# A change to a kernel

A Trainium2 kernel in Tile. Each change is traced through the code before it is run; then its result is given, and at the end why.

## The inputs

From the reference program:

~~~python
kernel_name = 'mk_conv_preact_d2_conv_nhwc128_a2a4be'
~~~

The reference program's inputs, by name, type and shape:

~~~text
x: float32 [1, 256, 256, 128]
L0_conv_ln_scale: float32 [128]
L0_conv_ln_bias: float32 [128]
L0_conv_Wq: float32 [128, 128]
L0_conv_Wk: float32 [128, 128]
L0_conv_Wv: float32 [128, 128]
L0_conv_Wb: float32 [128, 4]
L0_conv_Wg: float32 [128, 128]
L0_conv_Wo: float32 [128, 128]
L1_conv_w_in: float32 [512, 128]
L1_conv_conv_w: float32 [256, 1, 3, 3]
L1_conv_conv_b: float32 [256]
L1_conv_x_proj_w: float32 [4, 40, 256]
L1_conv_dt_w: float32 [4, 256, 8]
L1_conv_dt_b: float32 [4, 256]
L1_conv_A_logs: float32 [1024, 16]
L1_conv_Ds: float32 [1024]
L1_conv_ln_w: float32 [256]
L1_conv_ln_b: float32 [256]
L1_conv_w_out: float32 [128, 256]
~~~

## The kernel

This version passes the check below. Parts that the changes do not touch are left out, as marked.

~~~python
import math
from contextlib import ExitStack
import numpy as np
import concourse.bass as bass
import concourse.tile as tile
from concourse import mybir
from concourse._compat import with_exitstack
F32 = mybir.dt.float32
AF = mybir.ActivationFunctionType
ALU = mybir.AluOpType
AX = mybir.AxisListType
PSUM = bass.MemoryType.PSUM
ds = bass.ds
P = 128
N = 256
NT = N * N
C = 128
H, HD = 4, 32
DI = 256
NH = DI // P
DS = 16
DR = 8
KD = 4
RC = DR + DS
T = 512
BLK = 2048
NB = NT // BLK
SPB = BLK // T
EPS = 1e-5
def bcast(ap, axis, shape):
    return ap.unsqueeze(axis).to_broadcast(shape)
class Consts:
    pass
def load_consts(tc, pool, io):
    nc = tc.nc
    c = Consts()
    c.ident = pool.tile([P, P], F32, name="ident")
    nc.sync.dma_start(out=c.ident, in_=io["c_ident"])
    c.group = pool.tile([P, P], F32, name="group")
    nc.sync.dma_start(out=c.group, in_=io["c_group"])
    c.eps = pool.tile([P, 1], F32, name="eps")
    nc.vector.memset(c.eps, EPS)
    c.gn1 = pool.tile([P, 2], F32, name="gn1")
    c.gn2 = pool.tile([P, 2], F32, name="gn2")
    return c
def finish_group_stats(tc, pool, psum, c, stats, gn):
    nc = tc.nc
    mv = pool.tile([P, 2], F32, name="mv")
    nc.vector.bn_aggr(mv, stats)
    ps = psum.tile([P, 2], F32, name="gps")
    nc.tensor.matmul(ps[:, 0:1], c.group, mv[:, 0:1], start=True, stop=True)
    nc.vector.tensor_copy(gn[:, 0:1], ps[:, 0:1])
    d = pool.tile([P, 1], F32, name="d")
    nc.vector.tensor_tensor(d, mv[:, 0:1], gn[:, 0:1], ALU.subtract)
    t = pool.tile([P, 1], F32, name="t")
    nc.vector.scalar_tensor_tensor(t, d, d, mv[:, 1:2], ALU.mult, ALU.add)
    ps2 = psum.tile([P, 2], F32, name="gps")
    nc.tensor.matmul(ps2[:, 0:1], c.group, t, start=True, stop=True)
    sd = pool.tile([P, 1], F32, name="sd")
    nc.scalar.activation(sd, ps2[:, 0:1], AF.Sqrt, bias=c.eps)
    nc.vector.reciprocal(gn[:, 1:2], sd)
def group_stats(tc, io, c):
    nc = tc.nc
    x = io["x"].rearrange("b h w c -> (b h w) c")
    with tc.tile_pool(name="a_sb", bufs=3) as sb, tc.tile_pool(name="a_st", bufs=1) as one, tc.tile_pool(
        name="a_ps", bufs=3, space=PSUM
    ) as psum, tc.tile_pool(name="a_ps1", bufs=1, space=PSUM) as psum1:
        stats = one.tile([P, NT // T, 6], F32, name="stats")
        for b in range(NB):
            xb = sb.tile([P, BLK // P, C], F32, name="xb")
            nc.sync.dma_start(out=xb, in_=x[b * BLK : (b + 1) * BLK, :].rearrange("(j p) c -> p j c", p=P))
            xt = sb.tile([P, BLK], F32, name="xt")
            for s in range(SPB):
                ps = psum.tile([P, T], F32, name="ps")
# ... lines 75 to 80 left out
def pair_norm(tc, io, c):
    nc = tc.nc
    with tc.tile_pool(name="b_w", bufs=1) as wp, tc.tile_pool(name="b_io", bufs=3) as iop, tc.tile_pool(
        name="b_sb", bufs=3
    ) as sb, tc.tile_pool(name="b_cen", bufs=4, space=PSUM) as pcen, tc.tile_pool(
        name="b_ps", bufs=2, space=PSUM
    ) as psum:
        center = wp.tile([P, P], F32, name="center")
        nc.sync.dma_start(out=center, in_=io["c_center"])
        mean = wp.tile([P, P], F32, name="mean")
        nc.sync.dma_start(out=mean, in_=io["c_mean"])
        wb = wp.tile([P, H], F32, name="wb")
        nc.sync.dma_start(out=wb, in_=io["Wb"])
        lns = wp.tile([P, 2], F32, name="lns")
# ... lines 95 to 97 left out
        off = psum.tile([P, T], F32, name="var")
        nc.tensor.matmul(off[:, 0:1], center, c.gn1[:, 0:1], start=True, stop=True)
        cb = wp.tile([P, 1], F32, name="cb")
# ... lines 101 to 103 left out
        def load(b):
            if b < NB:
                xts[b] = iop.tile([P, BLK], F32, name="xt")
                nc.sync.dma_start(out=xts[b], in_=io["xT"][:, b * BLK : (b + 1) * BLK])
        def part(i):
            return i // SPB, slice(i % SPB * T, (i % SPB + 1) * T)
        def centered(i):
            b, cs = part(i)
            if i % SPB == 0:
                load(b + 2)
            cens[i] = pcen.tile([P, T], F32, name="cen")
            nc.tensor.matmul(cens[i], center, xts[b][:, cs], start=True, stop=True)
            sqs[i] = sb.tile([P, T], F32, name="sq")
            nc.scalar.activation(sqs[i], cens[i], AF.Square, bias=cb)
        def deviation(i):
            var = psum.tile([P, T], F32, name="var")
            nc.tensor.matmul(var, mean, sqs.pop(i), start=True, stop=True)
            rs = rss[i] = sb.tile([P, T], F32, name="rs")
            nc.scalar.activation(rs, var, AF.Ln, bias=c.eps)
            nc.scalar.activation(rs, rs, AF.Exp, scale=-0.5)
        def scaled(i):
            b, cs = part(i)
            if i % SPB == 0:
                zns[b] = iop.tile([P, BLK], F32, name="zn")
                bis[b] = iop.tile([H, BLK], F32, name="bi")
            zr = sb.tile([P, T], F32, name="zr")
            nc.vector.scalar_tensor_tensor(zr, cens.pop(i), cb, rss.pop(i), ALU.add, ALU.mult)
            nc.gpsimd.tensor_scalar(zns[b][:, cs], zr, lns[:, 0:1], lns[:, 1:2], ALU.mult, ALU.add)
        def biased(i):
            b, cs = part(i)
            pb = psum.tile([P, T], F32, name="pb")
            nc.tensor.matmul(pb[0:H, :], wb, zns[b][:, cs], start=True, stop=True)
            nc.vector.tensor_copy(bis[b][:, cs], pb[0:H, :])
            if i % SPB == SPB - 1:
                nc.sync.dma_start(out=io["znT"][:, b * BLK : (b + 1) * BLK], in_=zns.pop(b))
                nc.sync.dma_start(out=io["bias"][:, b * BLK : (b + 1) * BLK], in_=bis.pop(b))
# ... lines 140 to 148 left out
def attention(tc, io, c):
    nc = tc.nc
    NJ = N // P
    GB = 4
    RB = BLK // N
    with tc.tile_pool(name="c_w", bufs=1) as wp, tc.tile_pool(name="c_io", bufs=2) as iop, tc.tile_pool(
        name="c_sb", bufs=2
    ) as sb, tc.tile_pool(name="c_a", bufs=4) as ap, tc.tile_pool(
        name="c_pj", bufs=1, space=PSUM
    ) as pj, tc.tile_pool(name="c_sc", bufs=2, space=PSUM) as pscore, tc.tile_pool(
        name="c_tp", bufs=2, space=PSUM
    ) as ptr, tc.tile_pool(name="c_o", bufs=1, space=PSUM) as po:
        w = {}
        for name in ("Wq", "Wk", "Wv", "Wg", "Wo"):
            w[name] = wp.tile([P, P], F32, name=name)
            nc.sync.dma_start(out=w[name], in_=io[name])
        bias = wp.tile([P, NJ, H, N], F32, name="bias")
# ... lines 166 to 171 left out
        with tc.For_i(0, NB // GB, 1, name="rows") as it:
            zts, xts, gates, x1s, sts, qkvs, ats, gos, ans = {}, {}, {}, {}, {}, {}, {}, {}, {}
            def block(g):
                zts[g] = iop.tile([P, BLK], F32, name="zt")
                nc.sync.dma_start(out=zts[g], in_=io["znT"][:, ds(it * (GB * BLK) + g * BLK, BLK)])
                xts[g] = iop.tile([P, BLK], F32, name="xt")
                nc.sync.dma_start(out=xts[g], in_=io["xT"][:, ds(it * (GB * BLK) + g * BLK, BLK)])
                gates[g] = iop.tile([P, BLK], F32, name="gate")
                for s in range(SPB):
                    cs = slice(s * T, (s + 1) * T)
                    pg = pj.tile([P, T], F32, name="pj")
                    nc.tensor.matmul(pg, w["Wg"], zts[g][:, cs], start=True, stop=True)
                    nc.scalar.activation(gates[g][:, cs], pg, AF.Sigmoid)
                x1s[g] = iop.tile([P, BLK], F32, name="x1")
                sts[g] = iop.tile([P, SPB, 6], F32, name="st")
            def project(g, s):
                zt = zts[g]
                cs = slice(s * T, (s + 1) * T)
                pq = pj.tile([P, T], F32, name="pj")
                nc.tensor.matmul(pq, w["Wq"], zt[:, cs], start=True, stop=True)
                qs = sb.tile([P, T], F32, name="qs")
                nc.scalar.activation(qs, pq, AF.Copy, scale=1.0 / math.sqrt(HD))
                pk = pj.tile([P, T], F32, name="pj")
                nc.tensor.matmul(pk, w["Wk"], zt[:, cs], start=True, stop=True)
                kt = sb.tile([P, T], F32, name="kt")
                nc.vector.tensor_copy(kt, pk)
                pv = pj.tile([P, T // P, P], F32, name="pj")
                for m in range(T // P):
                    nc.tensor.matmul(
                        pv[:, m, :], zt[:, s * T + m * P : s * T + (m + 1) * P], w["Wv"], start=True, stop=True
                    )
                v = sb.tile([P, T // P, P], F32, name="v")
                nc.vector.tensor_copy(v, pv)
                qkvs[g, s] = qs, kt, v
            def scores(g, s, r):
                qs, kt, _ = qkvs[g, s]
                sc = [ap.tile([P, H, N], F32, name="sc") for _ in range(NJ)]
                nm = [ap.tile([P, H], F32, name="nm") for _ in range(NJ)]
                for hh in range(H // 2):
                    ps = pscore.tile([P, 2, T], F32, name="ps")
# ... lines 212 to 235 left out
                for jt in range(NJ):
                    ex = ap.tile([P, H, N], F32, name="ex")
                    sm = ap.tile([P, H], F32, name="sm")
# ... lines 239 to 247 left out
                    rs = ap.tile([P, H], F32, name="rs")
                    nc.vector.reciprocal(rs, sm)
                    an = ap.tile([P, H, N], F32, name="an")
                    nc.gpsimd.tensor_tensor(an, ex, bcast(rs, 2, [P, H, N]), ALU.mult)
                    ans[g, s, r].append(an)
            def turn(g, s, r):
                at = sb.tile([P, H, NJ, N], F32, name="at")
                for jt, an in enumerate(ans.pop((g, s, r))):
                    for hh in range(H // 2):
                        tp = ptr.tile([P, 2, NJ, P], F32, name="tp")
# ... lines 258 to 268 left out
            def values(at, go, g, s, r):
                v = qkvs[g, s][2]
                pso = po.tile([P, N], F32, name="pso")
                for h in range(H):
                    hs = slice(h * HD, (h + 1) * HD)
                    for k in range(NJ):
                        nc.tensor.matmul(
                            pso[hs, :], v[:, r * NJ + k, hs], at[:, h, k, :], start=(k == 0), stop=(k == NJ - 1)
                        )
                g0 = s * T + r * N
                nc.vector.tensor_tensor(go[:, r * N : (r + 1) * N], pso, gates[g][:, g0 : g0 + N], ALU.mult)
            def residual(go, g, s):
                cs = slice(s * T, (s + 1) * T)
                pw = pj.tile([P, T], F32, name="pj")
                nc.tensor.matmul(pw, w["Wo"], go, start=True, stop=True)
                nc.vector.tensor_tensor(x1s[g][:, cs], pw, xts[g][:, cs], ALU.add)
                nc.vector.bn_stats(sts[g][:, s, :], x1s[g][:, cs])
            rows = [(g, s, r) for g in range(GB) for s in range(SPB) for r in range(T // N)]
            def begin(g, s, r):
                if s == 0 and r == 0:
                    block(g)
                if r == 0:
                    project(g, s)
                scores(g, s, r)
            begin(*rows[0])
            for n, (g, s, r) in enumerate(rows):
                if n + 1 < len(rows):
                    begin(*rows[n + 1])
                if r == 0:
                    gos[g, s] = sb.tile([P, T], F32, name="go")
                at = turn(g, s, r)
                values(at, gos[g, s], g, s, r)
                if r == T // N - 1:
                    residual(gos.pop((g, s)), g, s)
                    if s == SPB - 1:
                        nc.sync.dma_start(out=io["x1T"][:, ds(it * (GB * BLK) + g * BLK, BLK)], in_=x1s[g])
                        nc.sync.dma_start(
                            out=io["stats2"][:, ds(it * (GB * SPB * 6) + g * SPB * 6, SPB * 6)],
                            in_=sts[g].rearrange("p a b -> p (a b)"),
                        )
    with tc.tile_pool(name="c_st", bufs=1) as one, tc.tile_pool(name="c_ps", bufs=1, space=PSUM) as psum1:
        stats = one.tile([P, NT // T * 6], F32, name="stats")
        nc.sync.dma_start(out=stats, in_=io["stats2"])
        finish_group_stats(tc, one, psum1, c, stats, c.gn2)
def conv(tc, io, c):
    nc = tc.nc
    R = 8
    RT = R * N
    QJ = T // P
    corners = (0, 2, 6, 8)
    others = (1, 3, 4, 5, 7)
    with tc.tile_pool(name="d_w", bufs=1) as wp, tc.tile_pool(name="d_in", bufs=2) as inp, tc.tile_pool(
        name="d_sb", bufs=2
    ) as sb, tc.tile_pool(name="d_out", bufs=2) as op, tc.tile_pool(name="d_ps", bufs=3, space=PSUM) as psum, tc.tile_pool(
        name="d_pd", bufs=1, space=PSUM
    ) as pdp:
        win = wp.tile([P, DI], F32, name="win")
        nc.sync.dma_start(out=win, in_=io["w_inT"][:, 0:DI])
        w4 = wp.tile([P, 4, DI], F32, name="w4")
        for x, t in enumerate(corners):
            nc.sync.dma_start(out=w4[:, x, :], in_=io["conv_wT"][t].partition_broadcast(P))
        nc.vector.tensor_tensor(w4, w4, bcast(win, 1, [P, 4, DI]), ALU.mult)
        cw = wp.tile([P, 9, NH], F32, name="cw")
        nc.sync.dma_start(out=cw, in_=io["conv_wT"].rearrange("t (h p) -> p t h", p=P))
        cb = wp.tile([P, NH], F32, name="cb")
        nc.sync.dma_start(out=cb, in_=io["conv_b"].rearrange("(h p) -> p h", p=P))
        xpc = wp.tile([P, NH, KD * RC], F32, name="xpc")
        nc.sync.dma_start(out=xpc, in_=io["x_proj_c"].rearrange("(h p) r -> p h r", p=P))
        xpb = wp.tile([P, NH, KD * DS], F32, name="xpb")
        nc.sync.dma_start(out=xpb, in_=io["x_proj_b"].rearrange("(h p) r -> p h r", p=P))
        dsk = wp.tile([P, KD, DI], F32, name="dsk")
        nc.sync.dma_start(out=dsk.rearrange("p k d -> p (k d)"), in_=io["Ds"].partition_broadcast(P))
        sk = wp.tile([P, DI], F32, name="sk")
        nc.vector.tensor_reduce(sk, dsk.rearrange("p k d -> p d k"), AX.X, ALU.add)
        for b in range(N // R):
            toks = slice(b * RT, (b + 1) * RT)
            lo, hi = max(b * R - 1, 0), min(b * R + R + 1, N)
            off = lo - (b * R - 1)
            raw = inp.tile([P, R + 2, N], F32, name="raw")
            rows = hi - lo
            nc.sync.dma_start(
                out=raw[:, off : off + rows, :].rearrange("p r w -> p (r w)"), in_=io["x1T"][:, lo * N : hi * N]
            )
            pad = inp.tile([P, R + 2, N + 2], F32, name="pad")
            nc.gpsimd.memset(pad[:, :, 0:1], 0.0)
            nc.gpsimd.memset(pad[:, :, N + 1 : N + 2], 0.0)
            if off:
                nc.gpsimd.memset(pad[:, 0, :], 0.0)
            if off + rows < R + 2:
                nc.gpsimd.memset(pad[:, R + 1, :], 0.0)
            nc.vector.tensor_scalar(
                pad[:, off : off + rows, 1 : N + 1],
                raw[:, off : off + rows, :],
                c.gn2[:, 0:1],
                c.gn2[:, 1:2],
                ALU.subtract,
                ALU.mult,
            )
            rr = T // N
            xi = inp.tile([P, NH, R + 2, N + 2], F32, name="xi")
            nc.gpsimd.memset(xi[:, :, :, 0:1], 0.0)
            nc.gpsimd.memset(xi[:, :, :, N + 1 : N + 2], 0.0)
            for r in range(0, R + 2, rr):
                for h in range(NH):
                    rows = min(rr, R + 2 - r)
                    pi = psum.tile([P, T], F32, name="ps").rearrange("p (r w) -> p r w", w=N)[:, 0:rows, :]
                    nc.tensor.matmul(
                        pi, win[:, h * P : (h + 1) * P], pad[:, r : r + rows, 1 : N + 1], start=True, stop=True
                    )
                    nc.scalar.copy(xi[:, h, r : r + rows, 1 : N + 1], pi)
            xk = op.tile([P, RT // P, DI], F32, name="xk")
            y0 = op.tile([P, RT // P, DI], F32, name="y0")
            bk = op.tile([P, KD, RT // P, DS], F32, name="bk")
            dc = op.tile([P, RT], F32, name="dc")
            for q in range(RT // T):
                qs = slice(q * QJ, (q + 1) * QJ)
                xc = sb.tile([P, NH, T], F32, name="xc")
                for h in range(NH):
                    ps = psum.tile([P, T], F32, name="ps")
                    for x, t in enumerate(corners):
                        dy, dx = divmod(t, 3)
                        nc.tensor.matmul(
                            ps.rearrange("p (r w) -> p r w", w=N),
                            w4[:, x, h * P : (h + 1) * P],
                            pad[:, q * rr + dy : q * rr + dy + rr, dx : dx + N],
                            start=(x == 0),
                            stop=(x == len(corners) - 1),
                        )
                    acc = sb.tile([P, T], F32, name="acc")
                    for x, t in enumerate(others):
                        dy, dx = divmod(t, 3)
                        nc.vector.scalar_tensor_tensor(
                            acc.rearrange("p (r w) -> p r w", w=N),
                            xi[:, h, q * rr + dy : q * rr + dy + rr, dx : dx + N],
                            cw[:, t, h : h + 1],
                            (acc if x else ps).rearrange("p (r w) -> p r w", w=N),
                            ALU.mult,
                            ALU.add,
                        )
                    sg = sb.tile([P, T], F32, name="sg")
                    nc.scalar.activation(sg, acc, AF.Sigmoid, bias=cb[:, h : h + 1])
                    nc.vector.scalar_tensor_tensor(xc[:, h, :], acc, cb[:, h : h + 1], sg, ALU.add, ALU.mult)
                pd = pdp.tile([P, T], F32, name="pd")
                for h in range(NH):
                    nc.tensor.matmul(
                        pd[0 : KD * RC, :], xpc[:, h, :], xc[:, h, :], start=(h == 0), stop=(h == NH - 1)
                    )
                nc.scalar.copy(dc[0 : KD * RC, q * T : (q + 1) * T], pd[0 : KD * RC, :])
                pb = pdp.tile([P, QJ, KD * DS], F32, name="pb")
                for j in range(QJ):
                    for h in range(NH):
                        nc.tensor.matmul(
                            pb[:, j, :], xc[:, h, j * P : (j + 1) * P], xpb[:, h, :], start=(h == 0), stop=(h == NH - 1)
                        )
                nc.vector.tensor_copy(bk[:, :, qs, :].rearrange("p k j n -> p j k n"), pb.rearrange("p j (k n) -> p j k n", n=DS))
                pt = pdp.tile([P, QJ, DI], F32, name="pt")
                for j in range(QJ):
                    for h in range(NH):
                        nc.tensor.transpose(pt[:, j, h * P : (h + 1) * P], xc[:, h, j * P : (j + 1) * P], c.ident)
                nc.scalar.copy(xk[:, qs, :], pt)
                nc.vector.tensor_tensor(y0[:, qs, :], pt, bcast(sk, 1, [P, QJ, DI]), ALU.mult)
            nc.scalar.dma_start(out=io["xk"][toks, :].rearrange("(j p) c -> p j c", p=P), in_=xk)
            nc.scalar.dma_start(out=io["y"][toks, :].rearrange("(j p) c -> p j c", p=P), in_=y0)
            nc.scalar.dma_start(out=io["dc1"][:, toks], in_=dc[0 : KD // 2 * RC, :])
            nc.scalar.dma_start(out=io["dc0"][:, toks], in_=dc[KD // 2 * RC : KD * RC, :])
            for k in range(KD):
                nc.scalar.dma_start(out=io["bk"][k, toks, :].rearrange("(j p) n -> p j n", p=P), in_=bk[:, k])
def swap(tc, io, src, dst):
    nc = tc.nc
    B = 128
    Q = 16
    PR = KD // 2 * RC
    s = io[src].rearrange("p (i h w) -> i p h w", h=B, w=N)
    d = io[dst].rearrange("p (w i h) -> i p w h", i=N // B, h=B)
    with tc.tile_pool(name=f"s_{dst}", bufs=1) as sb:
        for j in range(N // B):
            a = sb.tile([P, B, B], F32, name="a")
            for i in range(N // B):
                for q in range(0, B, B // 4):
                    nc.sync.dma_start(
                        out=a[i * PR : (i + 1) * PR, q : q + B // 4, :],
                        in_=s[i, :, q : q + B // 4, j * B : (j + 1) * B],
                    )
            o = sb.tile([P, B, B], F32, name="o")
            for n, q in enumerate(range(0, B, Q)):
                to, of = o[0 : N // B * PR, q : q + Q, :], a[0 : N // B * PR, :, q : q + Q].rearrange("p h w -> p w h")
                if n % 2:
                    nc.scalar.copy(to, of)
                else:
                    nc.vector.tensor_copy(to, of)
                for i in range(N // B):
                    nc.scalar.dma_start(
                        out=d[i, :, j * B + q : j * B + q + Q, :], in_=o[i * PR : (i + 1) * PR, q : q + Q, :]
                    )
def turned(nc, c, out, in_, start, stop):
    nc.tensor.matmul(out, in_, c.ident, is_transpose=True, start=start, stop=stop, skip_group_check=True)
def scans(tc, io, c):
    nc = tc.nc
    TB = 1024
    NJ = TB // P
    LAG = 3
    HS = 6
    DA = 6
    LOOP = 18 if N == 256 else 6
    PB = T // DI
    with tc.tile_pool(name="e_w", bufs=1) as wp, tc.tile_pool(name="e_1", bufs=1) as sb1, tc.tile_pool(
        name="e_2", bufs=2
    ) as sb2, tc.tile_pool(name="e_ps", bufs=1, space=PSUM) as psum:
        dtw = wp.tile([P, KD, DI], F32, name="dtw")
        nc.sync.dma_start(out=dtw[0:DR], in_=io["dt_wT"])
        nc.sync.dma_start(out=dtw[DR : DR + 1].rearrange("o k d -> o (k d)"), in_=io["dt_b"].rearrange("(o k) d -> o (k d)", o=1))
        A = wp.tile([P, KD * NH, DS], F32, name="A")
# ... lines 481 to 483 left out
        state = wp.tile([P, DS, NH], F32, name="state")
        def ring(name, n, shape, pool=wp):
            return [pool.tile(shape, F32, name=f"{name}{i}") for i in range(n)]
        DJ = NJ // 2
# ... lines 488 to 502 left out
        def mm():
            count[0] += 1
            return mms[count[0] % 2]
        class Scan:
            def __init__(self, x, k):
                self.x, self.k = x, k
                self.across = k % 2 == 1
                self.back = k >= 2
                rows = io["dcT" if self.across else "dc0"][self.back * RC : (self.back + 1) * RC, :]
                self.dt, self.C = rows[0:DR], rows[DR:RC]
        class Block:
            def __init__(self, S, b, it=0):
                self.S, self.b, self.it = S, b, it
                self.n = S.x * (NT // TB) + b
                self.delta, self.dxt, self.bt = (r[b % 2] for r in (deltas, dxts, bts))
                self.y, self.xk, self.dt = ybs[0], xks[0], dts[0]
                self.pieces = None
                self.free, self.started = set(), set()
            def where(self, unit=1):
                n = TB // unit
                if self.S.back:
                    return ds((NT - TB * (self.b + 1)) // unit - self.it * (LOOP * n), n)
                return ds(self.b * n + self.it * (LOOP * n), n)
            def rows(self, of):
                if not self.S.across:
                    return of[self.where(), :].rearrange("(j p) c -> p j c", p=P)
                of = of.rearrange("(g p w) c -> p g w c", p=P, w=N)
                return of[:, :, self.where(N), :].rearrange("p g w c -> p g (w c)")
            def slot(self, j):
                G, W = N // P, TB // N
                return (j % G) * W + j // G if self.S.across else j
            def as_rows(self, tile):
                return tile.rearrange("p (g w) c -> p g (w c)", g=N // P) if self.S.across else tile
            def in_order(self, tile, i, n):
                G, W = N // P, TB // N
                if self.S.across:
                    return tile.rearrange("p (g w) c -> p w g c", g=G)[:, i * W // n : (i + 1) * W // n]
                return tile[:, i * NJ // n : (i + 1) * NJ // n, :].rearrange("p (w g) c -> p w g c", g=G)
            def load(self):
                nc.sync.dma_start(out=self.dt[0:DR, :], in_=self.S.dt[:, self.where()])
            def load_tokens(self):
                nc.sync.dma_start(out=self.as_rows(self.bt), in_=self.rows(io["bk"][self.S.k]))
                nc.sync.dma_start(out=self.as_rows(self.xk), in_=self.rows(io["xk"]))
            def advance(self, now, after):
                if self.pieces is None:
                    self.pieces = begin(self)
                while self.pieces and self.pieces[0][:2] <= (now, after):
                    _, _, f, *args = self.pieces.pop(0)
                    f(*args)
        def begin(B):
            k = B.S.k
            B.pu, B.e = {}, None
            def rate(h):
                if B.e is None:
                    B.e = sb1.tile([P, NH, TB], F32, name="e")
                pu = B.pu[h] = mm()
                for q in range(0, TB, T):
                    nc.tensor.matmul(
                        pu[:, q : q + T],
                        dtw[0 : DR + 1, k, h * P : (h + 1) * P],
                        B.dt[0 : DR + 1, q : q + T],
                        start=True,
                        stop=True,
                    )
            def size(h):
                nc.scalar.activation(B.e[:, h, :], B.pu[h], AF.Abs)
            def exp():
                nc.scalar.activation(B.e, B.e, AF.Exp, scale=-1.0)
            def log():
                B.lw = sb1.tile([P, NH, TB], F32, name="lw")
                nc.scalar.activation(B.lw, B.e, AF.Ln, bias=1.0)
            def one_plus():
                B.w = sb1.tile([P, NH, TB], F32, name="w")
                nc.scalar.activation(B.w, B.e, AF.Identity, bias=1.0)
            def rest():
                nc.scalar.activation(B.w, B.w, AF.Identity, scale=-1.0, bias=1.0)
            def less(h):
                nc.gpsimd.tensor_tensor(B.lw[:, h, :], B.lw[:, h, :], B.w[:, h, :], ALU.add)
            def log1p(h):
                nc.gpsimd.tensor_tensor(B.lw[:, h, :], B.lw[:, h, :], B.e[:, h, :], ALU.add)
            def softplus(h):
                nc.vector.scalar_tensor_tensor(B.delta[:, h, :], B.pu[h], 0.0, B.lw[:, h, :], ALU.max, ALU.add)
            def turn_rate(i):
                B.pt = mm().rearrange("p (j d) -> p j d", d=DI)
                for j in range(NJ // 2):
                    for h in range(NH):
                        at = (i * NJ // 2 + j) * P
                        nc.tensor.transpose(B.pt[:, j, h * P : (h + 1) * P], B.delta[:, h, at : at + P], c.ident)
            def times_x(i):
                G = N // P
                nc.vector.tensor_tensor(
                    B.dxt[:, i * NJ // 2 : (i + 1) * NJ // 2, :].rearrange("p (w g) c -> p w g c", g=G),
                    B.pt.rearrange("p (w g) c -> p w g c", g=G),
                    B.in_order(B.xk, i, 2),
                    ALU.mult,
                )
# ... lines 599 to 620 left out
        def fetch(B, m):
            nc.sync.dma_start(out=ccs[m % 4], in_=B.S.C[m : m + 1, B.where()].partition_broadcast(P))
        def scale(B, m, h):
            dg, bu = dgs[m % 4], bus[m % 4]
            for j in range(h * DJ // 2, (h + 1) * DJ // 2):
                nc.scalar.activation(dg[:, j, :], c.ident, AF.Copy, scale=B.bt[:, B.slot(j), m : m + 1])
                at = B.slot(DJ + j)
                nc.scalar.activation(bu[:, j, :], B.dxt[:, DJ + j, :], AF.Copy, scale=B.bt[:, at, m : m + 1])
        def decay(B, m, h):
            da = das[((B.n * DS + m) * NH + h) % DA]
            nc.scalar.activation(da, B.delta[:, h, :], AF.Exp, scale=A[:, B.S.k * NH + h, m : m + 1])
        def turn(B, m, h):
            d1 = B.d1 = mm()
            dg, bu = dgs[m % 4], bus[m % 4]
            hc = slice(h * P, (h + 1) * P)
            for j in range(DJ):
                nc.tensor.matmul(d1[:, j * P : (j + 1) * P], B.dxt[:, j, hc], dg[:, j, :], start=True, stop=True)
            for j in range(DJ, NJ):
                nc.tensor.transpose(d1[:, j * P : (j + 1) * P], bu[:, j - DJ, hc], c.ident)
            d1s.append(d1)
        d1s = []
        def recur(B, m, h):
            hs = hss[(B.n * DS + m) % HS]
            o, d0, d1 = hs[:, h, :], das[((B.n * DS + m) * NH + h) % DA], d1s.pop(0)
            if B.S.back:
                o, d0, d1 = o[:, ::-1], d0[:, ::-1], d1[:, ::-1]
            nc.vector.tensor_tensor_scan(o, d0, d1, state[:, m, h : h + 1], ALU.mult, ALU.add)
            last = 0 if B.S.back else TB - 1
            nc.vector.tensor_copy(state[:, m, h : h + 1], hs[:, h, last : last + 1])
            nc.gpsimd.tensor_tensor(hs[:, h, :], hs[:, h, :], ccs[m % 4], ALU.mult)
        waiting = []
        def collect(B, m, h, j):
            g, r = divmod(B.slot(j), PB)
            first = m == 0 and h == 0 and g not in B.started
            turned(
                nc,
                c,
                pys[g][:, r, h * P : (h + 1) * P],
                hss[(B.n * DS + m) % HS][:, h, j * P : (j + 1) * P],
                first,
                m == DS - 1,
            )
            B.started.add(g)
        def collect_some(most):
            for x in list(waiting):
                if most == 0:
                    break
                B, _, _, j = x
                if B.slot(j) // PB in B.free:
                    waiting.remove(x)
                    collect(*x)
                    most -= 1
        def evict(B, after, part):
            n = NJ // PB // 2
            for g in range(part * n, (part + 1) * n):
                to = B.y[:, g * PB : (g + 1) * PB, :]
                nc.vector.tensor_tensor(to, to, pys[g], ALU.add)
                if after:
                    after.free.add(g)
            if part == 1:
                nc.sync.dma_start(out=B.rows(io["y"]), in_=B.as_rows(B.y))
        U = NH * DS
        share = {6: 0, 7: 8, 8: 0, 18: 3, 20: 3, 22: 5, 24: 5}
        def body(blocks, before, after):
# ... lines 685 to 690 left out
            def at(u):
                x, s = divmod(u, U)
                return (at_hand[x], *divmod(s, NH)) if x in at_hand else None
            def do(f, u):
                if at(u):
                    f(*at(u))
# ... lines 697 to 709 left out
            for x, B in enumerate(blocks):
                nxt = at_hand.get(x + 1)
                for s in range(U):
# ... lines 713 to 724 left out
                    if at(u - LAG * NH):
                        waiting.extend((*at(u - LAG * NH), j) for j in range(NJ))
                    collect_some(len(waiting) if s == LAG * NH - 1 else share.get(s, 10))
                    if x - 1 in at_hand and s in (6, 8):
                        evict(at_hand[x - 1], B, (s - 6) // 2)
# ... lines 730 to 737 left out
            if not after:
                waiting.extend((*at(u), j) for u in range(own * U - LAG * NH, own * U) for j in range(NJ))
                collect_some(len(waiting))
                for part in range(2):
                    evict(blocks[-1], None, part)
# ... lines 743 to 745 left out
        first = (n - passes * LOOP) // 4 * 2
# ... lines 747 to 765 left out
def output(tc, io, c):
    nc = tc.nc
    out = io["out"].rearrange("b h w c -> (b h w) c")
    TB = 1024
    NJ = TB // P
    QJ = T // P
    with tc.tile_pool(name="f_w", bufs=1) as wp, tc.tile_pool(name="f_in", bufs=3) as inp, tc.tile_pool(
        name="f_sb", bufs=2
    ) as sb, tc.tile_pool(name="f_ps", bufs=2, space=PSUM) as psum, tc.tile_pool(
        name="f_po", bufs=1, space=PSUM
    ) as po:
        wz = wp.tile([P, DI], F32, name="wz")
        nc.sync.dma_start(out=wz, in_=io["w_inT"][:, DI : 2 * DI])
        wo = wp.tile([P, NH, C], F32, name="wo")
        nc.sync.dma_start(out=wo, in_=io["w_outT"].rearrange("(h p) c -> p h c", p=P))
        ln = wp.tile([P, 2, NH], F32, name="ln")
        nc.sync.dma_start(out=ln[:, 0, :], in_=io["ln_w"].rearrange("(h p) -> p h", p=P))
        nc.sync.dma_start(out=ln[:, 1, :], in_=io["ln_b"].rearrange("(h p) -> p h", p=P))
        for b in range(NT // TB):
            cols = slice(b * TB, (b + 1) * TB)
            xt = inp.tile([P, TB], F32, name="xt")
            nc.sync.dma_start(out=xt, in_=io["x1T"][:, cols])
            y = inp.tile([P, NJ, DI], F32, name="y")
            nc.sync.dma_start(out=y, in_=io["y"][cols, :].rearrange("(j p) c -> p j c", p=P))
            xn = sb.tile([P, TB], F32, name="xn")
            nc.vector.tensor_scalar(xn, xt, c.gn2[:, 0:1], c.gn2[:, 1:2], ALU.subtract, ALU.mult)
            st = sb.tile([P, NJ, 6], F32, name="st")
            mv = sb.tile([P, NJ, 2], F32, name="mv")
# ... lines 794 to 796 left out
            sd = sb.tile([P, NJ], F32, name="sd")
            nc.scalar.activation(sd, mv[:, :, 1], AF.Sqrt, bias=c.eps)
            rs = sb.tile([P, NJ], F32, name="rs")
# ... lines 800 to 802 left out
            ot = sb.tile([P, NJ, C], F32, name="ot")
            for s in range(TB // T):
                cs = slice(s * T, (s + 1) * T)
                yz = sb.tile([P, NH, T], F32, name="yz")
                z = sb.tile([P, NH, T], F32, name="z")
                for h in range(NH):
                    pz = psum.tile([P, T], F32, name="pz")
                    nc.tensor.matmul(pz, wz[:, h * P : (h + 1) * P], xn[:, cs], start=True, stop=True)
                    nc.scalar.activation(z[:, h, :], pz, AF.Silu)
                    pt = psum.tile([P, QJ, P], F32, name="pt")
# ... lines 813 to 818 left out
                pw = po.tile([P, T], F32, name="pw")
                for h in range(NH):
                    nc.tensor.matmul(pw, wo[:, h, :], yz[:, h, :], start=(h == 0), stop=(h == NH - 1))
                r = sb.tile([P, T], F32, name="r")
                nc.vector.tensor_tensor(r, pw, xt[:, cs], ALU.add)
                pr = po.tile([P, QJ, C], F32, name="pr")
# ... lines 825 to 828 left out
SCRATCH = {
# ... lines 830 to 842 left out
def build(ctx: ExitStack, tc: tile.TileContext, io):
    const = ctx.enter_context(tc.tile_pool(name="const", bufs=1))
    c = load_consts(tc, const, io)
    group_stats(tc, io, c)
    pair_norm(tc, io, c)
    attention(tc, io, c)
    conv(tc, io, c)
    swap(tc, io, "dc1", "dcT")
    scans(tc, io, c)
    output(tc, io, c)
def shape_constants():
    f = np.float32
    eye = np.eye(P, dtype=f)
    return {
        "c_ident": eye,
        "c_group": np.kron(np.eye(32, dtype=f), np.full((4, 4), 0.25, f)),
        "c_center": eye - np.full((P, P), 1.0 / P, f),
        "c_mean": np.full((P, P), 1.0 / P, f),
    }
# ... lines 862 to 875 left out
def kernel(**inputs):
# ... lines 877 to 879 left out
    arrays, io = {}, {}
    for name, a in {**layout({k: np.asarray(v) for k, v in inputs.items()}), **shape_constants()}.items():
        arrays[f"in_{name}"] = a
        io[name] = nc.dram_tensor(f"in_{name}", a.shape, mybir.dt.from_np(a.dtype), kind="ExternalInput").ap()
    for name, shape in SCRATCH.items():
        io[name] = nc.dram_tensor(f"mid_{name}", shape, F32, kind="Internal").ap()
    io["out"] = nc.dram_tensor("out_0", (1, N, N, C), F32, kind="ExternalOutput").ap()
# ... lines 887 to 891 left out
~~~

## The check

Each version is built for the chip and then run in the instruction-level simulator with its race detector on. The run must end, and the outputs must be finite and agree with the reference within bounds. A version can fail by a data race, a semaphore race, a deadlock, NaN or inf, wrong values, a read of memory that it has not written, or a refusal by the build. The simulator fills memory that was never written with NaN and refuses most reads of bytes that still belong to an earlier tile. Tile gives a tile its slot at its first write; tiles of one tag take their slots in the order in which the code first writes them, while other ready work may be reordered; a deadlock over slots is found when the kernel is built. The race detector takes semaphore waits and drains, with what follows from them, as order. Queue order serves between TensorE's matmuls and transposes, except in the row-tile case below; on another engine it does not order a compute instruction's write after an earlier compute instruction's read, whatever the distance. It also counts as data races, when nothing orders them, two engines on one PSUM bank and 32-partition quadrant, reads included; two matmuls from different row tiles of one tiling mode into one bank and quadrant; and two Pool instructions in which different Q7 cores both read or both write the same 16 partitions, the cores being counted from each operand's start partition. A wait on an engine's compute instruction covers its earlier compute instructions. Most reads of SBUF or PSUM bytes last written under another tensor's name are refused, padding included.

## Change 1, to the kernel above

~~~diff
--- before.py
+++ after.py
@@ -315,19 +315,25 @@
     R = 8
     RT = R * N
     QJ = T // P
-    corners = (0, 2, 6, 8)
-    others = (1, 3, 4, 5, 7)
-    with tc.tile_pool(name="d_w", bufs=1) as wp, tc.tile_pool(name="d_in", bufs=2) as inp, tc.tile_pool(
-        name="d_sb", bufs=2
-    ) as sb, tc.tile_pool(name="d_out", bufs=2) as op, tc.tile_pool(name="d_ps", bufs=3, space=PSUM) as psum, tc.tile_pool(
+    QB = RT // T
+    rr = T // N
+    K = NT // T
+    fused = (0, 8)
+    scaled = (2, 6, 1, 7)
+    others = (3, 4, 5)
+    with tc.tile_pool(name="d_w", bufs=1) as wp, tc.tile_pool(name="d_raw", bufs=1) as rawp, tc.tile_pool(
+        name="d_in", bufs=2
+    ) as inp, tc.tile_pool(name="d_sb", bufs=3) as sb, tc.tile_pool(name="d_pr", bufs=6) as prp, tc.tile_pool(
+        name="d_out", bufs=2
+    ) as op, tc.tile_pool(name="d_ps", bufs=3, space=PSUM) as psum, tc.tile_pool(
         name="d_pd", bufs=1, space=PSUM
     ) as pdp:
         win = wp.tile([P, DI], F32, name="win")
         nc.sync.dma_start(out=win, in_=io["w_inT"][:, 0:DI])
-        w4 = wp.tile([P, 4, DI], F32, name="w4")
-        for x, t in enumerate(corners):
-            nc.sync.dma_start(out=w4[:, x, :], in_=io["conv_wT"][t].partition_broadcast(P))
-        nc.vector.tensor_tensor(w4, w4, bcast(win, 1, [P, 4, DI]), ALU.mult)
+        w2 = wp.tile([P, len(fused), DI], F32, name="w2")
+        for x, t in enumerate(fused):
+            nc.sync.dma_start(out=w2[:, x, :], in_=io["conv_wT"][t].partition_broadcast(P))
+        nc.vector.tensor_tensor(w2, w2, bcast(win, 1, [P, len(fused), DI]), ALU.mult)
         cw = wp.tile([P, 9, NH], F32, name="cw")
         nc.sync.dma_start(out=cw, in_=io["conv_wT"].rearrange("t (h p) -> p t h", p=P))
         cb = wp.tile([P, NH], F32, name="cb")
@@ -340,99 +346,197 @@
         nc.sync.dma_start(out=dsk.rearrange("p k d -> p (k d)"), in_=io["Ds"].partition_broadcast(P))
         sk = wp.tile([P, DI], F32, name="sk")
         nc.vector.tensor_reduce(sk, dsk.rearrange("p k d -> p d k"), AX.X, ALU.add)
-        for b in range(N // R):
-            toks = slice(b * RT, (b + 1) * RT)
+        raws, pads, xis, bks, dcs = {}, {}, {}, {}, {}
+        pss, acc2s, prods, sgs, xcs, pds, pbs, pts, accs = {}, {}, {}, {}, {}, {}, {}, {}, {}
+        halves = range(NH)
+        def lines(ap):
+            return ap.rearrange("p (r w) -> p r w", w=N)
+        def extent(b):
             lo, hi = max(b * R - 1, 0), min(b * R + R + 1, N)
-            off = lo - (b * R - 1)
-            raw = inp.tile([P, R + 2, N], F32, name="raw")
-            rows = hi - lo
-            nc.sync.dma_start(
-                out=raw[:, off : off + rows, :].rearrange("p r w -> p (r w)"), in_=io["x1T"][:, lo * N : hi * N]
+            return lo, hi, lo - (b * R - 1)
+        def load(b):
+            if 0 <= b < N // R:
+                lo, hi, off = extent(b)
+                raws[b] = rawp.tile([P, R + 2, N], F32, name="raw")
+                nc.sync.dma_start(
+                    out=raws[b][:, off : off + hi - lo, :].rearrange("p r w -> p (r w)"),
+                    in_=io["x1T"][:, lo * N : hi * N],
+                )
+        def framed(b):
+            if 0 <= b < N // R:
+                lo, hi, off = extent(b)
+                rows = hi - lo
+                pad = pads[b] = inp.tile([P, R + 2, N + 2], F32, name="pad")
+                nc.gpsimd.memset(pad[:, :, 0:1], 0.0)
+                nc.gpsimd.memset(pad[:, :, N + 1 : N + 2], 0.0)
+                if off:
+                    nc.gpsimd.memset(pad[:, 0, :], 0.0)
+                if off + rows < R + 2:
+                    nc.gpsimd.memset(pad[:, R + 1, :], 0.0)
+                nc.vector.tensor_scalar(
+                    pad[:, off : off + rows, 1 : N + 1],
+                    raws.pop(b)[:, off : off + rows, :],
+                    c.gn2[:, 0:1],
+                    c.gn2[:, 1:2],
+                    ALU.subtract,
+                    ALU.mult,
+                )
+                xi = xis[b] = inp.tile([P, NH, R + 2, N + 2], F32, name="xi")
+                nc.gpsimd.memset(xi[:, :, :, 0:1], 0.0)
+                nc.gpsimd.memset(xi[:, :, :, N + 1 : N + 2], 0.0)
+        parts = [(r, h) for r in range(0, R + 2, rr) for h in halves]
+        def project(b, n):
+            r, h = parts[n]
+            rows = min(rr, R + 2 - r)
+            pi = lines(pdp.tile([P, T], F32, name="pi"))[:, 0:rows, :]
+            nc.tensor.matmul(
+                pi, win[:, h * P : (h + 1) * P], pads[b][:, r : r + rows, 1 : N + 1], start=True, stop=True
             )
-            pad = inp.tile([P, R + 2, N + 2], F32, name="pad")
-            nc.gpsimd.memset(pad[:, :, 0:1], 0.0)
-            nc.gpsimd.memset(pad[:, :, N + 1 : N + 2], 0.0)
-            if off:
-                nc.gpsimd.memset(pad[:, 0, :], 0.0)
-            if off + rows < R + 2:
-                nc.gpsimd.memset(pad[:, R + 1, :], 0.0)
-            nc.vector.tensor_scalar(
-                pad[:, off : off + rows, 1 : N + 1],
-                raw[:, off : off + rows, :],
-                c.gn2[:, 0:1],
-                c.gn2[:, 1:2],
-                ALU.subtract,
-                ALU.mult,
+            nc.scalar.copy(xis[b][:, h, r : r + rows, 1 : N + 1], pi)
+        def shifted(frame, u, t):
+            dy, dx = divmod(t, 3)
+            r = u % QB * rr + dy
+            return frame[..., r : r + rr, dx : dx + N]
+        def corners(u, h):
+            ps = pss[u, h] = psum.tile([P, T], F32, name="ps")
+            for x, t in enumerate(fused):
+                nc.tensor.matmul(
+                    lines(ps),
+                    w2[:, x, h * P : (h + 1) * P],
+                    shifted(pads[u // QB], u, t),
+                    start=(x == 0),
+                    stop=(x == len(fused) - 1),
+                )
+        def products(u, h):
+            xi = xis[u // QB][:, h]
+            prods[u, h] = []
+            for t in scaled[1:]:
+                pr = prp.tile([P, T], F32, name="pr")
+                nc.scalar.activation(lines(pr), shifted(xi, u, t), AF.Copy, scale=cw[:, t, h : h + 1])
+                prods[u, h].append(pr)
+        def sums(u, h):
+            xi = xis[u // QB][:, h]
+            t = scaled[0]
+            acc2 = acc2s[u, h] = sb.tile([P, T], F32, name="acc2")
+            nc.gpsimd.tensor_scalar(lines(acc2), shifted(xi, u, t), cw[:, t, h : h + 1], None, ALU.mult)
+            for pr in prods.pop((u, h)):
+                nc.gpsimd.tensor_tensor(acc2, acc2, pr, ALU.add)
+        def taps(u, h):
+            xi = xis[u // QB][:, h]
+            acc = accs[u, h] = sb.tile([P, T], F32, name="acc")
+            nc.vector.tensor_tensor(acc, pss.pop((u, h)), acc2s.pop((u, h)), ALU.add)
+            for t in others:
+                nc.vector.scalar_tensor_tensor(
+                    lines(acc), shifted(xi, u, t), cw[:, t, h : h + 1], lines(acc), ALU.mult, ALU.add
+                )
+        def sigmoid(u, h):
+            sgs[u, h] = sb.tile([P, T], F32, name="sg")
+            nc.scalar.activation(sgs[u, h], accs[u, h], AF.Sigmoid, bias=cb[:, h : h + 1])
+        def silu(u, h):
+            if h == 0:
+                xcs[u] = sb.tile([P, NH, T], F32, name="xc")
+            nc.vector.scalar_tensor_tensor(
+                xcs[u][:, h, :], accs.pop((u, h)), cb[:, h : h + 1], sgs.pop((u, h)), ALU.add, ALU.mult
             )
-            rr = T // N
-            xi = inp.tile([P, NH, R + 2, N + 2], F32, name="xi")
-            nc.gpsimd.memset(xi[:, :, :, 0:1], 0.0)
-            nc.gpsimd.memset(xi[:, :, :, N + 1 : N + 2], 0.0)
-            for r in range(0, R + 2, rr):
-                for h in range(NH):
-                    rows = min(rr, R + 2 - r)
-                    pi = psum.tile([P, T], F32, name="ps").rearrange("p (r w) -> p r w", w=N)[:, 0:rows, :]
+        def rates(u):
+            pd = pds[u] = pdp.tile([P, T], F32, name="pd")
+            for h in halves:
+                nc.tensor.matmul(
+                    pd[0 : KD * RC, :], xpc[:, h, :], xcs[u][:, h, :], start=(h == 0), stop=(h == NH - 1)
+                )
+        def bs(u):
+            pb = pbs[u] = pdp.tile([P, QJ, KD * DS], F32, name="pb")
+            for j in range(QJ):
+                for h in halves:
                     nc.tensor.matmul(
-                        pi, win[:, h * P : (h + 1) * P], pad[:, r : r + rows, 1 : N + 1], start=True, stop=True
+                        pb[:, j, :],
+                        xcs[u][:, h, j * P : (j + 1) * P],
+                        xpb[:, h, :],
+                        start=(h == 0),
+                        stop=(h == NH - 1),
                     )
-                    nc.scalar.copy(xi[:, h, r : r + rows, 1 : N + 1], pi)
-            xk = op.tile([P, RT // P, DI], F32, name="xk")
-            y0 = op.tile([P, RT // P, DI], F32, name="y0")
-            bk = op.tile([P, KD, RT // P, DS], F32, name="bk")
-            dc = op.tile([P, RT], F32, name="dc")
-            for q in range(RT // T):
-                qs = slice(q * QJ, (q + 1) * QJ)
-                xc = sb.tile([P, NH, T], F32, name="xc")
-                for h in range(NH):
-                    ps = psum.tile([P, T], F32, name="ps")
-                    for x, t in enumerate(corners):
-                        dy, dx = divmod(t, 3)
-                        nc.tensor.matmul(
-                            ps.rearrange("p (r w) -> p r w", w=N),
-                            w4[:, x, h * P : (h + 1) * P],
-                            pad[:, q * rr + dy : q * rr + dy + rr, dx : dx + N],
-                            start=(x == 0),
-                            stop=(x == len(corners) - 1),
-                        )
-                    acc = sb.tile([P, T], F32, name="acc")
-                    for x, t in enumerate(others):
-                        dy, dx = divmod(t, 3)
-                        nc.vector.scalar_tensor_tensor(
-                            acc.rearrange("p (r w) -> p r w", w=N),
-                            xi[:, h, q * rr + dy : q * rr + dy + rr, dx : dx + N],
-                            cw[:, t, h : h + 1],
-                            (acc if x else ps).rearrange("p (r w) -> p r w", w=N),
-                            ALU.mult,
-                            ALU.add,
-                        )
-                    sg = sb.tile([P, T], F32, name="sg")
-                    nc.scalar.activation(sg, acc, AF.Sigmoid, bias=cb[:, h : h + 1])
-                    nc.vector.scalar_tensor_tensor(xc[:, h, :], acc, cb[:, h : h + 1], sg, ALU.add, ALU.mult)
-                pd = pdp.tile([P, T], F32, name="pd")
-                for h in range(NH):
-                    nc.tensor.matmul(
-                        pd[0 : KD * RC, :], xpc[:, h, :], xc[:, h, :], start=(h == 0), stop=(h == NH - 1)
-                    )
-                nc.scalar.copy(dc[0 : KD * RC, q * T : (q + 1) * T], pd[0 : KD * RC, :])
-                pb = pdp.tile([P, QJ, KD * DS], F32, name="pb")
-                for j in range(QJ):
-                    for h in range(NH):
-                        nc.tensor.matmul(
-                            pb[:, j, :], xc[:, h, j * P : (j + 1) * P], xpb[:, h, :], start=(h == 0), stop=(h == NH - 1)
-                        )
-                nc.vector.tensor_copy(bk[:, :, qs, :].rearrange("p k j n -> p j k n"), pb.rearrange("p j (k n) -> p j k n", n=DS))
-                pt = pdp.tile([P, QJ, DI], F32, name="pt")
-                for j in range(QJ):
-                    for h in range(NH):
-                        nc.tensor.transpose(pt[:, j, h * P : (h + 1) * P], xc[:, h, j * P : (j + 1) * P], c.ident)
-                nc.scalar.copy(xk[:, qs, :], pt)
-                nc.vector.tensor_tensor(y0[:, qs, :], pt, bcast(sk, 1, [P, QJ, DI]), ALU.mult)
-            nc.scalar.dma_start(out=io["xk"][toks, :].rearrange("(j p) c -> p j c", p=P), in_=xk)
-            nc.scalar.dma_start(out=io["y"][toks, :].rearrange("(j p) c -> p j c", p=P), in_=y0)
-            nc.scalar.dma_start(out=io["dc1"][:, toks], in_=dc[0 : KD // 2 * RC, :])
-            nc.scalar.dma_start(out=io["dc0"][:, toks], in_=dc[KD // 2 * RC : KD * RC, :])
-            for k in range(KD):
-                nc.scalar.dma_start(out=io["bk"][k, toks, :].rearrange("(j p) n -> p j n", p=P), in_=bk[:, k])
+        def turned(u):
+            pt = pts[u] = pdp.tile([P, QJ, DI], F32, name="pt")
+            xc = xcs.pop(u)
+            for j in range(QJ):
+                for h in halves:
+                    nc.tensor.transpose(pt[:, j, h * P : (h + 1) * P], xc[:, h, j * P : (j + 1) * P], c.ident)
+        def save_rates(u):
+            b, q = divmod(u, QB)
+            if q == 0:
+                dcs[b] = op.tile([P, RT], F32, name="dc")
+            nc.scalar.copy(dcs[b][0 : KD * RC, q * T : (q + 1) * T], pds.pop(u)[0 : KD * RC, :])
+            if q == QB - 1:
+                toks = slice(b * RT, (b + 1) * RT)
+                dc = dcs.pop(b)
+                nc.sync.dma_start(out=io["dc1"][:, toks], in_=dc[0 : KD // 2 * RC, :])
+                nc.sync.dma_start(out=io["dc0"][:, toks], in_=dc[KD // 2 * RC : KD * RC, :])
+        def save_bs(u):
+            b, q = divmod(u, QB)
+            if q == 0:
+                bks[b] = op.tile([P, KD, RT // P, DS], F32, name="bk")
+            nc.scalar.copy(
+                bks[b][:, :, q * QJ : (q + 1) * QJ, :].rearrange("p k j n -> p j k n"),
+                pbs.pop(u).rearrange("p j (k n) -> p j k n", n=DS),
+            )
+            if q == QB - 1:
+                toks = slice(b * RT, (b + 1) * RT)
+                bk = bks.pop(b)
+                for k in range(KD):
+                    nc.sync.dma_start(out=io["bk"][k, toks, :].rearrange("(j p) n -> p j n", p=P), in_=bk[:, k])
+        def save_tokens(u):
+            xk = op.tile([P, QJ, DI], F32, name="xk")
+            nc.scalar.copy(xk, pts[u])
+            nc.sync.dma_start(out=io["xk"][u * T : (u + 1) * T, :].rearrange("(j p) c -> p j c", p=P), in_=xk)
+        def save_skip(u):
+            y0 = op.tile([P, QJ, DI], F32, name="y0")
+            nc.vector.tensor_tensor(y0, pts.pop(u), bcast(sk, 1, [P, QJ, DI]), ALU.mult)
+            nc.sync.dma_start(out=io["y"][u * T : (u + 1) * T, :].rearrange("(j p) c -> p j c", p=P), in_=y0)
+        def when(step, u, *rest):
+            if 0 <= u < K:
+                step(u, *rest)
+        with tc.manual_schedule():
+            load(0)
+            framed(0)
+            load(1)
+            for n in range(len(parts)):
+                project(0, n)
+            framed(1)
+            load(2)
+            share = [parts[i::QB] for i in range(QB)]
+            first = [sum(len(x) for x in share[:i]) for i in range(QB)]
+            for u in range(-1, K + 2):
+                b, q = divmod(u + 1, QB)
+                todo = list(range(first[q], first[q] + len(share[q]))) if u + 1 < K and b + 1 < N // R else []
+                def some(n=1):
+                    for _ in range(n):
+                        if todo:
+                            project(b + 1, todo.pop(0))
+                when(products, u + 1, 0)
+                when(corners, u + 1, 0)
+                when(sums, u + 1, 0)
+                when(save_rates, u - 2)
+                when(taps, u, 0)
+                some()
+                when(sigmoid, u, 0)
+                when(silu, u - 1, NH - 1)
+                when(corners, u + 1, 1)
+                when(save_bs, u - 2)
+                when(save_tokens, u - 2)
+                when(save_skip, u - 2)
+                some()
+                when(products, u + 1, 1)
+                when(sums, u + 1, 1)
+                when(taps, u, 1)
+                when(rates, u - 1)
+                some(9)
+                when(silu, u, 0)
+                when(sigmoid, u, 1)
+                when(bs, u - 1)
+                when(turned, u - 1)
+                if q == QB - 1 and u >= 0:
+                    framed(b + 2)
+                    load(b + 3)
 def swap(tc, io, src, dst):
     nc = tc.nc
     B = 128
~~~

### Trace

1. Hunks in order.
- Hunk 1: taps are regrouped as `fused = (0, 8)`, `scaled = (2, 6, 1, 7)`, `others = (3, 4, 5)`. New pools are `d_raw` (bufs 1, tag raw) and `d_pr` (bufs 6, tag pr). `d_sb` goes to bufs 3. `w4` becomes `w2` [P, 2, 256].
- Hunk 2: the block loop becomes step functions over u = 0..127, written skewed inside `tc.manual_schedule()`. `pi` moves to `d_pd` under its own tag. `acc2` is new. ScalarE scaled copies and GpSimd multiply and adds are new. `xk` and `y0` shrink to [P, 4, 256]. The `bk` evacuation moves to ScalarE and the stores to `nc.sync`.

2. Constants. RT = 2048, QB = 4, rr = 2, K = 128, QJ = 4, 32 blocks. `parts` has r = 0, 2, 4, 6, 8 times two halves, 10 entries. `share` lengths are 3, 3, 2, 2 and `first` is 0, 3, 6, 8, so `todo` is [0,1,2], [3,4,5], [6,7], [8,9]. `some()`, `some()`, `some(9)` empty it on each trip.

3. PSUM space. `d_ps` holds tag ps, 3 banks. `d_pd` holds pi (2 KiB, 1 bank), pd (1), pb (4·64·4 = 1 KiB, padded to 1) and pt (4·256·4 = 4 KiB, 2). The total is 8 of 8 banks, which fits exactly.

4. SBUF bytes per partition.
- `d_w`: win 1024, w2 2048, cw 72, cb 8, xpc 768, xpb 512, dsk 4096, sk 1024 = 9,552.
- raw: 10,240.
- `d_in`: pad 10,320 and xi 20,640, times 2 = 61,920.
- `d_sb`: acc2, acc, sg 2,048 each and xc 4,096, times 3 = 30,720.
- pr: 12,288.
- `d_out`: dc 8,192, bk 4,096, xk 4,096, y0 4,096, times 2 = 40,960.
The sum is 165,680 plus about 1 KiB of constants. The Trainium skill, SBUF — State Buffer, gives about 208 KiB usable, so over 40 KiB remain.

5. Are all nine taps present and rightly indexed? The three tuples together cover 0 to 8 once each. `shifted` gives r = (u % 4)·2 + dy, at most rows 8:10 of 10, and columns dx : dx+256 within 258. That equals the old `q * rr + dy`. `xi` is the projection of `pad` by `win`, so taps 2 and 6 taken as `cw[:, t, h]` times `xi` equal the former fused form. `taps` starts with `acc = ps + acc2`, one PSUM input, then adds taps 3, 4, 5. The sum is unchanged up to rounding.

6. Is `xi` written before it is read? Block 0 is projected in full in the preamble. Block b+1 is projected on the trips with (u+1)//4 = b and first read by `products(u + 1, 0)` one trip after q = 3. Border columns come from the memsets in `framed`. For b = 31 `todo` is empty through `b + 1 < N // R`. All ten rows of both halves are covered.

7. Dictionary order. On trip u, `taps(u, 0)` pops `pss` and `acc2s` filled on trip u−1. `silu(u - 1, 1)` uses `sgs[u-1, 1]` and `xcs[u-1]` from the end of trip u−1. `rates`, `bs` and `turned` of u−1 follow it, and their saves come on the next trip before the next writes of pd, pb and pt. The last trip, u = 129, saves unit 127. No key is missing.

8. Small tags, slot against code order.
- ps (3): written (u+1,0), (u+1,1). At `corners(u + 1, 0)` the live tiles are (u,0) and (u,1), making three. `taps(u, 0)` is written before `corners(u + 1, 1)` and frees one.
- acc2 (3): same pattern, with `sums(u + 1, 1)` after `taps(u, 0)`.
- acc (3): (u−1,1) and (u,0) are live, `silu(u - 1, 1)` frees the first, then (u,1) is written.
- sg peaks at two, xc at two. pr has three per call, read by the `sums` that follows. pi is copied out directly after its matmul.
None of these exceeds its slots.

9. raw, one slot. `load(0)`, `framed(0)` reads it, `load(1)`, `framed(1)` reads it, `load(2)`. In the loop `framed(b + 2)` precedes `load(b + 3)`. At u = 2, b = 0, q = 3: `framed(2)` pops `raws[2]`, and `load(3)` follows. Each load comes after the read that frees the slot.

10. pad and xi, two slots each. After the preamble pad0, pad1, xi0, xi1 hold them. `framed(2)` is written at the end of u = 2 and needs pad0 and xi0 released. The last reader of pad0 is `corners(3, 1)`, on trip u = 2, earlier in the code. `products(3, h)` and `sums(3, h)` also read xi0 on trip u = 2. But `taps` opens with `xi = xis[u // QB][:, h]`, and `taps(3, 0)` and `taps(3, 1)` run on trip u = 3, after `framed(2)`. So the GpSimd `memset(xi[:, :, :, 0:1], 0.0)` of xi2 is written before the last VectorE readers of xi0, and must hold until they finish.

11. Does that close a cycle? The stalled memset is on GpSimd. `taps(3, h)` needs ps(3,h), whose matmuls are written on trip u = 2, and acc2(3,h), whose GpSimd instructions precede the memset. It needs a slot for acc(3,0): acc(2,1) is live, acc(2,0) was freed by `silu(2, 0)`. VectorE on trip 3 before `taps(3, 1)`: the `tensor_scalar` of pad2, which needs raw2 and the pad0 slot, then `taps(3, 0)`, `silu(2, 1)` (needs `sigmoid(2, 1)` of trip 2) and `save_skip(1)` (needs `turned(1)` of trip 2 and `save_tokens(1)`, both touching pt).

12. The ScalarE side of that chain, taken in code order. Before `save_tokens(1)` on trip 3 stand `products(4, 0)`, `save_rates(1)`, the copy of `project(2, 0)` from the first `some()`, `sigmoid(3, 0)` and `save_bs(1)`. At u = 3, b = 1, q = 0, so `project(2, 0)` copies into xi2. xi2 has no slot until `taps(3, 1)` ends. `save_skip(1)` reads pt, the same banks as the earlier `nc.scalar.copy(xk, pts[u])`, and two engines on one bank must be ordered (the Trainium skill, PSUM — Partial Sum Buffer, reads included; it also states that the ScalarE, VectorE and GpSimd queues are strict FIFO). The chain is then: copy into xi2 waits for xi0's release, which waits for `taps(3, 1)`, which stands behind `save_skip(1)` on VectorE, which waits for `save_tokens(1)`, which stands behind the copy into xi2 on ScalarE. With each engine issuing in code order this is a cycle. A scheduler free to reorder would lift `save_tokens(1)` over the blocked copy, but the block is under `tc.manual_schedule()`. That this context keeps code order is a guess here.

13. Remaining places. GpSimd touches only SBUF (xi, cw, acc2, pr), all from partition 0, so each core keeps its own 16 partitions. The ScalarE copy of pb into `bk` has a 3-dimensional free pattern with partitions from dim 0. The stores name the same DRAM rows as before, since u·512 = b·2048 + q·512.

14. Weighing. Space, values and first writes hold. The one fault is the xi tag: two slots, with xi2 first written while xi0 still has readers later in the code, and a ScalarE–VectorE cycle through pt at u = 3 once code order is kept per engine. If the context still allowed reordering, the version would likely pass. The skewed hand ordering points to code order being kept, so the forecast is a deadlock over slots found at build.

Verdict before the run: it deadlocks (chance of passing: 25 in 100).

### Result

The version deadlocked.

~~~text
DeadlockException: Deadlock detected!
Tile xi_6569 (needed by I-6570, InstMemset from kernel.py::385) is waiting for a slot of tag 'xi' (without tag= or offset=, a tile's tag is its name) of pool 'd_in' (bufs=2); all of that tag's slots are held by xi_6277, xi_6316.
Tile pi_6610 (needed by I-6611, InstMatmult from kernel.py::392) is waiting for a slot of tag 'pi' (without tag= or offset=, a tile's tag is its name) of pool 'd_pd' (bufs=1); all of that tag's slots are held by pi_6594.
If the tiles on a line above must be live at the same time, raise bufs= for their tag or give some of them another tag.
  line 991, in kernel: with tile.TileContext(nc) as tc:
~~~

## Trying a fix

Steps 10 to 12 found it: `xi_6569` is block 2's tile, and `xi_6277` and `xi_6316` are blocks 0 and 1. On the second line `pi_6594` is `project(2, 0)`, uncopied without xi2; `pi_6610` follows. A third `xi` slot is needed; delaying `framed` would starve `project`.

~~~diff
--- before.py
+++ after.py
@@ -324,5 +324,5 @@
     with tc.tile_pool(name="d_w", bufs=1) as wp, tc.tile_pool(name="d_raw", bufs=1) as rawp, tc.tile_pool(
         name="d_in", bufs=2
-    ) as inp, tc.tile_pool(name="d_sb", bufs=3) as sb, tc.tile_pool(name="d_pr", bufs=6) as prp, tc.tile_pool(
+    ) as inp, tc.tile_pool(name="d_xi", bufs=3) as xip, tc.tile_pool(name="d_sb", bufs=3) as sb, tc.tile_pool(name="d_pr", bufs=6) as prp, tc.tile_pool(
         name="d_out", bufs=2
     ) as op, tc.tile_pool(name="d_ps", bufs=3, space=PSUM) as psum, tc.tile_pool(
@@ -382,5 +382,5 @@
                     ALU.mult,
                 )
-                xi = xis[b] = inp.tile([P, NH, R + 2, N + 2], F32, name="xi")
+                xi = xis[b] = xip.tile([P, NH, R + 2, N + 2], F32, name="xi")
                 nc.gpsimd.memset(xi[:, :, :, 0:1], 0.0)
                 nc.gpsimd.memset(xi[:, :, :, N + 1 : N + 2], 0.0)
~~~

With three slots xi2 takes a free one, and xi3, first written at the end of u = 6, reuses xi0's slot, last read by `taps(3, 1)` on trip 3. Later blocks repeat this spacing. SBUF grows by 20,640 to 186,320 bytes plus constants, under 208 KiB. pad keeps two slots, since `corners(3, 1)` precedes `framed(2)`. Every other tag's release precedes its reuse in code order. The remaining risk is a race or a wrong value that the deadlock hid. Chance of passing: 88 in 100.

The patched version passed the check.

The pass confirms that a third `xi` slot cures the fault; the version was not run on a chip. It adds no order and keeps the whole change, at the price of 20,640 more SBUF bytes per partition. That a third slot "is needed" is not shown, and "delaying `framed` would starve `project`" holds only while `share` projects on trip 3; a second place is a `share` empty at q = 0, with `framed` after `taps(u, 1)` of that trip.

## Why change 1 failed

A tile takes its slot at its first write and, when all slots of its tag are held, waits until a holder's last access ends; the check states the first half, the deadlock message shows the waiting. Before the change each block's taps were all written inside that block's own pass of the loop, so the first write of the tile two blocks later always came after them, and two slots were enough.

On a chip. The build stops while the instructions are being ordered, so no program exists and nothing reaches a chip.

The trace in hindsight. Steps 10 and 12 decided it. One detail is false: step 11 puts the `tensor_scalar` of pad2 on trip 3, while `framed(2)` writes it at the end of trip 2; the order on VectorE stays the same. The list in step 13 of what GpSimd touches leaves out pad, which is also in SBUF. The path through pt in step 12 is consistent with the message but not named by it, so it stays likely. The trace did not follow the matmul of `project(2, 1)` waiting for pi; step 8 closed pi on code order alone. Steps 12 and 14 rested on a guess about `tc.manual_schedule()`; the deadlock shows that the scheduler did not reorder around the blocked work. The patched version keeps the taps, operands and trip order; the space count of step 4 left room for the third slot.

To carry over. When a loop is skewed by hand inside `tc.manual_schedule()`, find for each tag the trip of the last access to the oldest tile, including the most delayed stage, and check that the first write of the tile reusing its slot comes later in the code. If it does not, follow each engine's queue from every blocked writer back to that access.
